# A change to a kernel

A Trainium2 kernel in raw Bass. Each change is traced through the code before it is run; then its result is given, and at the end why.

## The inputs

The reference program's inputs, by name, type and shape:

~~~text
x: float32 [16, 128, 256]
ctx_512: float32 [16, 128, 64]
L0_xattn_Wq: float32 [256, 256]
L0_xattn_Wkv_expand: float32 [512, 64]
L0_xattn_Wout: float32 [256, 256]
L0_ffn_gate_w: float32 [256, 32]
L0_ffn_w_gate: float32 [32, 256, 96]
L0_ffn_w_up: float32 [32, 256, 96]
L0_ffn_w_down: float32 [32, 96, 256]
~~~

## The kernel

This version passes the check below. Parts that the changes do not touch are left out, as marked.

~~~python
import itertools
from contextlib import ExitStack
import concourse.bass as bass
from concourse import mybir
F32 = mybir.dt.float32
BF16 = mybir.dt.bfloat16
I32 = mybir.dt.int32
ALU = mybir.AluOpType
ACT = mybir.ActivationFunctionType
ET = mybir.EngineType
AX_X = mybir.AxisListType.X
P = 128
NB, D = 16, 256
NH, HD = 16, 16
SEG, DIL = 64, 2
GR = SEG // DIL
NG = P // GR
PAIRS = D // 32
LAT = 64
NE, INTER, TOPK = 32, 96, 8
CAP = 2 * (NB * P * TOPK // NE)
XW = D + 2 * NE
QT = CAP // P
STRIDE = (QT + 1) * P
MAXB = NB * P * TOPK // P + NE
UN = 8
AHEAD = 3
TAB = MAXB + 2 * UN
LEAD = UN - 2
IDLE = 2 * UN + 2
XG_ROWS = NE * STRIDE + IDLE * P
SUMS = 4
Y_ROWS = NB * P + P
LOADS = (2, 2, 4, 4, 4)
LAST = (4, 4, 4, 2, 2)
GU = 2 * 2 * INTER
WX = GU + D
FAR = 65536.0
EPS = 1e-5
LOW = -87.3
FIRST_CONST = 4
B_CONST = FIRST_CONST + 23
N_CONST = 49
assert MAXB % UN == 0
class Steps:
    def __init__(self, sem, names):
        self.sem, self.names = sem, names.split()
    def at(self, tile, name):
        return len(self.names) * tile + self.names.index(name) + 1
def there(tile):
    return not isinstance(tile, int) or tile >= 0
ROOT = "veps"
def first_token(g):
    return SEG * (g // DIL) + g % DIL
def build(nc, x, ctx_in, wq, wkv, wout, gate_w, w_gate, w_up, w_down, out):
    stack = ExitStack()
    with stack:
        def sb(name, shape, dt=F32):
            return stack.enter_context(nc.sbuf_tensor(name, shape, dt))
        def sem(name):
            return stack.enter_context(nc.semaphore(name))
        xg = nc.dram_tensor("queues", (XG_ROWS, XW), F32).ap()
        sums = [nc.dram_tensor(f"sums{k}", (Y_ROWS, D), F32).ap() for k in range(SUMS)]
        bank = [stack.enter_context(nc.psum_tensor(f"bank{i}", [P, 512], F32)) for i in range(8)]
# ... lines 65 to 80 left out
        before = sb("before", [P, P], BF16)
# ... lines 82 to 160 left out
        xtT = sb("xtT", [P, 2, 2, P])
        th = sb("th", [P, 2, INTER])
        tg = sb("tg", [P, 2, INTER])
        hg = sb("hg", [P, 2, INTER])
        hT = sb("hT", [INTER, 2, P])
        wcol = sb("wcol", [P, UN, 2], I32)
        ys = sb("ys", [P, UN, D])
# ... lines 168 to 196 left out
        peH = Steps(sem("peH"), "count place table")
        dveH = Steps(sem("dveH"), "took nblk nblkb skipb cum past tp n n2 fe fx tg tw tx")
        peF = {n: sem(f"peF_{n}") for n in ("xT", "gu", "hT", "y")}
        actF = {n: sem(f"actF_{n}") for n in ("xT", "th", "y")}
        dveF = {n: sem(f"dveF_{n}") for n in ("w", "tg", "hg", "hT")}
        drained = sem("drained")
        paired = sem("paired")
# ... lines 204 to 222 left out
        def three_stages(eng, step, tables):
            def at(k, par):
                if isinstance(k, int):
                    step(*(t if 0 <= t < NB else None for t in (k, k - 1, k - 2)), par)
                else:
                    step(k, k - 1, k - 2, par)
# ... lines 229 to 237 left out
        def neighbours(engine, entries, most):
            return nc.values_load_multi_w_load_instructions(
                entries, engines=(engine,), min_val=0, max_val=most,
                skip_runtime_bounds_check_because="the tables hold rows and columns of these arrays only")[1]
        def pad_queues(eng, engine, first, last):
            for e0 in range(first, last, 8):
                rows = neighbours(engine, tab_p[0:1, e0:e0 + 8], NE * STRIDE - P)
                for r in rows:
                    eng.dma_start(xg[bass.ds(r, P), :], zeros[:, :]).then_inc(pad_zero, 16)
        def store(eng, b, first, last):
            for g in range(first, last):
                t0 = first_token(g)
                eng.dma_start(out[b, t0:t0 + DIL * (GR - 1) + 1:DIL, :],
                              fin[GR * g:GR * (g + 1), b % 4, :]).then_inc(stored[b % 4], 16)
        def partial(b, k):
            return wall[:, (b * SUMS + k) * D:(b * SUMS + k + 1) * D]
        def wait_partials(eng, b):
            eng.wait_ge(y_in[[b < end for end in itertools.accumulate(LOADS)].index(True)], 16 * SUMS)
        @block.sync
        def _(sp):
            def load_x(g, b0, b1, s):
                t0 = first_token(g)
                sp.dma_start(xs[GR * g:GR * (g + 1), b0:b1, :],
                             x[b0:b1, t0:t0 + DIL * (GR - 1) + 1:DIL, :].rearrange("b i d -> i b d")
                             ).then_inc(s, 16)
# ... lines 263 to 288 left out
            def load_block(t, s, row):
                sp.dma_start(xt[:, s, :], xg[bass.ds(row, P), :]).then_inc(xt_in[s], 16)
            def rows_of(first):
                return neighbours(ET.SP, tab_x[0:1, bass.ds(first, UN)], XG_ROWS - P)
            for t, row in zip((0, 1), rows_of(0)[LEAD:]):
                load_block(t, t, row)
            for t, row in zip(range(2, UN + 2), rows_of(UN)):
                if t >= UN:
                    sp.wait_ge(peF["xT"], t - UN + 1)
                    sp.wait_ge(dveF["w"], t - UN + 1)
                load_block(t, t % UN, row)
            with sp.Fori(0, rounds) as j:
                rows = rows_of(j * UN + 2 * UN)
                for u in range(UN):
                    t = j * UN + u
                    turned = sp.snap(t + 3)
                    sp.wait_ge(peF["xT"], turned)
                    sp.wait_ge(dveF["w"], turned)
                    load_block(t, (u + 2) % UN, rows[u])
            sp.wait_ge(drained, 1)
# ... lines 309 to 322 left out
        def _(pool):
            n = 0
            def put(op, *args, **kw):
                nonlocal n
                if n:
                    pool.wait_ge(consts, n)
                op(*args, **kw).then_inc(consts, 1)
                n += 1
            def mask_x(a, par):
                if isinstance(a, int) and a in (0, 2):
                    pool.wait_ge(x_in[a // 2], 16 * NG)
                    pool.wait_ge(ctx_loaded[a // 2], 16)
                if there(a - 2):
                    pool.wait_ge(peA.sem, peA.at(a - 2, "o"))
                pool.tensor_tensor(gm[:, par, :], xs[:, bass.ds(a, 1), :].rearrange("p a d -> p (a d)"),
                                   own[:, :], ALU.mult).then_inc(poolA.sem, 1)
                pool.tensor_copy(ct[:, par, 0:LAT], cs[:, bass.ds(a, 1), :].rearrange("p a d -> p (a d)")
                                 ).then_inc(poolA.sem, 1)
# ... lines 341 to 394 left out
            def root_r(k):
                pool.wait_ge(dveN.sem, dveN.at(k, "vr"))
                pool.tensor_tensor(rz[:, 1:2], ve[:, 1:2], power[:, 1:2], ALU.pow
                                   ).then_inc(poolN.sem, 2 if isinstance(k, int) and k >= NB else 1)
            def root_a(k):
                pool.wait_ge(dveN.sem, dveN.at(k, "va"))
                pool.tensor_tensor(rz[:, 0:1], ve[:, 0:1], power[:, 0:1], ALU.pow
                                   ).then_inc(poolN.sem, 2 if isinstance(k, int) and k < 2 else 1)
            def step(a, b, r, par):
                if isinstance(a, int) and a == 0:
                    mask_x(1, 1)
                    root_a(0)
                    late_constants()
                    pool.wait_ge(consts, n)
                if a is not None and not (isinstance(a, int) and a >= NB - 2):
                    mask_x(a + 2, par)
                if isinstance(a, int) and a == 1:
                    for u in range(UN):
                        if u >= SUMS:
# ... lines 414 to 422 left out
                if r is not None:
# ... lines 424 to 426 left out
                    for k in range(TOPK):
                        if k == 3 and not (isinstance(r, int) and r == NB - 1):
                            root_r(r + 3)
                        if k == 6 and not (isinstance(r, int) and r >= NB - 3):
                            root_a(r + 3)
                        pool.indirect_dma_start(
# ... lines 433 to 437 left out
            def touch(u, n):
                pool.tensor_tensor(pscrap[:, u:u + 1], ident[0:1, 0:1], ident[0:1, 1:2], ALU.add).then_inc(held, n)
# ... lines 440 to 443 left out
            with pool.Fori(0, rounds) as j:
                for u in range(UN):
                    if u == 0:
                        pool.wait_ge(held, j * UN + UN)
                    pool.wait_ge(y_out[(u - SUMS) % UN], 16 * (j + (1 if u < SUMS else 2)))
                    pool.wait_ge(actF["y"], j * UN + (u + 3))
                    touch(u, 1)
                    pool.indirect_dma_start(
# ... lines 452 to 466 left out
        def _(pe):
# ... lines 468 to 483 left out
            def scores(b, g, par):
                m = g // 2
                pe.matmul(pS[g % 2][:, :], identb[:, :],
                          causal[:, :].unsqueeze(1).to_broadcast([P, 4, P]),
                          start=True, stop=False)
                pe.matmul(pS[g % 2][:, :], qS[:, g % 2, m, :], kP[:, par, m, :, :],
                          start=False, stop=True).then_inc((peS if g < 2 else peB).sem, 1)
            def turn_probs(b, g, bank_read):
                exp_done = actB if g else actE
                pe.wait_ge(exp_done.sem, exp_done.at(b, f"e{g}"))
                if bank_read is not None:
                    pe.wait_ge(*bank_read)
                for q in range(4):
                    ins = pe.transpose(pT[g % 2][:, q * P:(q + 1) * P], pr[:, g % 2, q, :], ident[:, :])
                ins.then_inc(peB.sem, 1)
            def values(b, g, par):
                pe.wait_ge(actB.sem, actB.at(b, f"T{g}"))
                m, s = g // 2, g % 2
                for q in range(4):
                    ins = pe.matmul(pO[32 * q:32 * q + 32, m * P:(m + 1) * P],
                                    vX[:, par, 4 * m + q, 2 * s:2 * s + 2, :].rearrange("p a c -> p (a c)"),
                                    prT[:, s, q, :], start=(s == 0), stop=(s == 1),
                                    tile_position=(0, 32 * q))
                ins.then_inc(peB.sem, 1)
            def front(a, par, r=None):
                if there(a - 1):
                    pe.wait_ge(dveA.sem, dveA.at(a - 1, "scale"))
                    pe.wait_ge(actA.sem, actA.at(a - 1, "v"))
# ... lines 512 to 522 left out
            def step(a, b, r, par):
# ... lines 524 to 529 left out
                if b is not None:
                    if there(b - 1):
                        pe.wait_ge(dveY.sem, dveY.at(b - 1, "add"))
                    values(b, 0, pb)
# ... lines 534 to 542 left out
                    turn_probs(b, 1, None)
                if r is not None:
                    pe.wait_ge(dveN.sem, dveN.at(r + 2, "x2"))
                    for kk in range(2):
                        ins = pe.transpose(pX[:, D + kk * P:D + (kk + 1) * P], x2[:, par, kk * P:(kk + 1) * P],
                                           ident[:, :])
                    ins.then_inc(peR.sem, 1)
                if b is not None:
                    scores(b, 3, pb)
                    values(b, 1, pb)
                    turn_probs(b, 2, (actB.sem, actB.at(b, "T0")))
                if r is not None:
                    if a is not None:
                        pe.wait_ge(dveA.sem, dveA.at(a, "scale"))
                    pe.wait_ge(actX.sem, actX.at(r + 2, "r"))
                    for kk in range(2):
                        ins = pe.matmul(pA[:, 0:NE], xT[:, 1, kk, :], gw[:, kk, :],
                                        start=(kk == 0), stop=(kk == 1))
                    ins.then_inc(peR.sem, 1)
                if a is not None:
                    pe.wait_ge(actA.sem, actA.at(a, "cT"))
                    for m in range(2):
                        pe.matmul(pC[:, m * P:(m + 1) * P], wkvT[:, m * P:(m + 1) * P], cT[:, :],
                                  start=True, stop=True)
                    pe.matmul(pC[:, D:2 * D], cT[:, :], wkvT[:, D:2 * D], start=True, stop=True
                              ).then_inc(peA.sem, 1)
                if a is not None:
                    pe.wait_ge(dveN.sem, dveN.at(a, "x1"))
                    for kk in range(2):
                        ins = pe.transpose(pX[:, kk * P:(kk + 1) * P], x1[:, par, kk * P:(kk + 1) * P], ident[:, :])
                    ins.then_inc(peA.sem, 1)
                if b is not None:
                    values(b, 2, pb)
                if a is not None:
                    pe.wait_ge(actX.sem, actX.at(a, "a"))
                if a is not None:
                    for m in range(2):
                        for kk in range(2):
                            ins = pe.matmul(pX[:, m * P:(m + 1) * P], wqT[:, kk, m * P:(m + 1) * P],
                                            xT[:, 0, kk, :], start=(kk == 0), stop=(kk == 1))
                    ins.then_inc(peA.sem, 1)
                if r is not None:
                    pe.wait_ge(dveR.sem, dveR.at(r, "pickb"))
                    pe.matmul(pA[:, NE:2 * NE], before[:, :], pickb[:, :], start=True, stop=False)
                    pe.matmul(pA[:, NE:2 * NE], onesb[:, :], seen[:, :], start=False, stop=True
                              ).then_inc(peR.sem, 1)
                if b is not None:
                    turn_probs(b, 3, (actB.sem, actB.at(b, "T1")))
                if a is not None:
                    pe.wait_ge(dveK, a + 1)
                    pe.wait_ge(actA.sem, actA.at(a, "q"))
                    scores(a, 0, par)
                if a is not None and not (isinstance(a, int) and a == NB - 1):
                    front(a + 1, 1 - par, r)
                if b is not None:
                    values(b, 3, pb)
                if b is not None:
                    pe.wait_ge(dveB.sem, dveB.at(b, "rX"))
                    for m in range(2):
                        ins = pe.transpose(pO[:, D + m * P:D + (m + 1) * P],
                                           rX[:, 8 * m:8 * m + 8, :].rearrange("p h c -> p (h c)"), ident[:, :])
                    ins.then_inc(peB.sem, 1)
                if a is not None:
                    if b is not None:
                        pe.wait_ge(actB.sem, actB.at(b, "e3"))
                    scores(a, 1, par)
                if b is not None:
                    pe.wait_ge(dveB.sem, dveB.at(b, "oT"))
                    for kk in range(2):
                        ins = pe.matmul(pO[:, D:2 * D], oT[:, kk, :], woT[:, kk, :],
                                        start=(kk == 0), stop=(kk == 1))
                    ins.then_inc(peB.sem, 1)
            front(0, 0)
            pe.wait_ge(consts, B_CONST)
            def tables():
                pe.wait_ge(dveR.sem, dveR.at(NB - 1, "seen"))
                pe.wait_ge(actB.sem, actB.at(NB - 1, "T3"))
                pe.matmul(pW[0:NE, NE:NE + 1], seen[:, :], onesb[:, 0:1], start=True, stop=True
                          ).then_inc(peH.sem, 1)
                pe.wait_ge(dveH.sem, dveH.at(0, "skipb"))
                pe.matmul(pW[0:NE, NE + 1:NE + 2], upto[:, :], nblkb[:, :], start=True, stop=True)
                pe.matmul(pW[0:1, 96:96 + NE], took[:, :], ident[0:NE, 0:NE], start=True, stop=True)
                pe.matmul(pW[0:1, 130:131], nblkb[:, :], onesb[0:NE, 0:1], start=True, stop=True
                          ).then_inc(peH.sem, 1)
                pe.wait_ge(dveH.sem, dveH.at(0, "n"))
                pe.matmul(pW[0:1, 140:140 + TAB], onesb[0:NE, 0:1], past[:, :], start=True, stop=True)
                pe.matmul(pW[0:1, 326:326 + TAB], skipb[:, :], past[:, :], start=True, stop=True
                          ).then_inc(peH.sem, 1)
                pe.wait_ge(dveH.sem, dveH.at(0, "tx"))
            three_stages(pe, step, tables)
            pe.wait_ge(experts_loaded, 16 * 3 * (NE // 8))
            rounds = pe.value_load(tab_n[0:1, 0:1], min_val=1, max_val=MAXB // UN)
            def block_T(t, u, j):
                s = u % UN
                pe.wait_ge(xt_in[s], 16 * (j + (u // UN + 1)))
                if there(t - 2):
                    pe.wait_ge(actF["xT"], t - 1)
                for kk in range(2):
                    ins = pe.transpose(bank[u % 2][:, kk * P:(kk + 1) * P],
                                       xt[:, s, kk:D:2], ident[:, :])
                ins.then_inc(peF["xT"], 1)
            def gu(t, u, e):
                pe.wait_ge(actF["xT"], t + 1)
                if there(t - 2):
                    pe.wait_ge(dveF["hg"], t - 1)
                for kk in range(2):
                    ins = pe.matmul(bank[2 + u % 2][:, 0:2 * INTER].rearrange("p (g i) -> p g i", g=2),
                                    xtT[:, u % 2, kk, :],
                                    wall[:, bass.ds(e, GU)].rearrange(
                                        "p (g k i) -> p g k i", g=2, k=2)[:, :, kk, :],
                                    start=(kk == 0), stop=(kk == 1))
                ins.then_inc(peF["gu"], 1)
            def turn_h(t, u):
                pe.wait_ge(dveF["hg"], t + 1)
                pe.transpose(bank[4 + u % 2][0:INTER, 0:P], hg[:, u % 2, :], ident[:, :]
                             ).then_inc(peF["hT"], 1)
            def down(t, u, e):
                pe.wait_ge(dveF["hT"], t + 1)
                pe.wait_ge(actF["y"], t + 1)
                pe.matmul(bank[6 + u % 2][:, 0:D], hT[:, u % 2, :], wall[0:INTER, bass.ds(e, WX)][:, GU:WX],
                          start=True, stop=True).then_inc(peF["y"], 1)
            for t in range(3):
                block_T(t, t, 0)
            last_two = [nc.alloc_register(ET.PE, f"last_two{u}") for u in range(2)]
            carried = [bass.RuntimeValue.of_register_unchecked(r).with_bounds(min_val=0, max_val=(NE - 1) * WX) for r in last_two]
            for t, e in zip((0, 1), neighbours(ET.PE, tab_g[0:1, LEAD:UN], (NE - 1) * WX)):
                pe.reg_mov(last_two[t], e)
                gu(t, t, e)
            turn_h(0, 0)
            with pe.Fori(0, rounds) as j:
                e = neighbours(ET.PE, tab_g[0:1, bass.ds(j * UN + UN, UN)], (NE - 1) * WX)
                for u in range(UN):
                    t = j * UN + u
                    block_T(t + 3, u + 3, j)
                    gu(t + 2, u, e[u])
                    turn_h(t + 1, u + 1)
                    down(t, u, e[u - 2] if u >= 2 else carried[u])
                for u in range(2):
                    pe.reg_mov(last_two[u], e[UN - 2 + u])
            for b in range(NB):
                ps = bank[b % 8]
                if b >= 8:
                    pe.wait_ge(actC, b - 7)
                wait_partials(pe, b)
                pe.matmul(ps[:, 0:D], ident[:, :], partial(b, 2), start=True, stop=False)
                pe.wait_ge(paired, b + 1)
                pe.matmul(ps[:, 0:D], ident[:, :], pair_y[:, b % 4, :], start=False, stop=False)
                pe.wait_ge(pooled, b + 1)
                pe.matmul(ps[:, 0:D], ident[:, :], pair_z[:, b % 4, :], start=False, stop=True).then_inc(peC, 1)
        @block.scalar
        def _(act):
            act.dma_start(pr[:, 0, :, :].rearrange("p a b -> p (a b)").rearrange("p (m d) -> p m d", m=2),
                          wq.rearrange("(m p) d -> p m d", p=P)).then_inc(small_loaded, 16)
            act.dma_start(pr[:, 1, :, :].rearrange("p a b -> p (a b)").rearrange("p (m d) -> p m d", m=2),
                          wout.rearrange("(m p) d -> p m d", p=P)).then_inc(small_loaded, 16)
            act.dma_start(prT[:, 0, 0:2, :].rearrange("p a b -> p (a b)").rearrange("p (m l) -> p m l", m=4),
                          wkv.rearrange("(m p) l -> p m l", p=P)).then_inc(small_loaded, 16)
            act.dma_start(gw[:, :, :], gate_w.rearrange("(k p) e -> p k e", p=P)).then_inc(small_loaded, 16)
            act.wait_ge(consts, FIRST_CONST)
            act.wait_ge(wt_ps, 1)
            act.copy(wqT[:, :, :].rearrange("p a b -> p (a b)"), bank[4][:, :]).then_inc(wt_sb, 1)
            act.copy(woT[:, :, :].rearrange("p a b -> p (a b)"), bank[5][:, :]).then_inc(wt_sb, 1)
            act.copy(wkvT[0:LAT, :], bank[6][0:LAT, :]).then_inc(wt_sb, 1)
            def exps(b, g):
                max_done = dveB if g else dveM
                act.wait_ge(max_done.sem, max_done.at(b, f"m{g}"))
                for q in range(4):
                    hd = 8 * (g // 2) + 2 * q + g % 2
                    ins = act.activation(pr[:, g % 2, q, :], pS[g % 2][:, q * P:(q + 1) * P], ACT.Exp,
                                         bias=nmax[:, 4 * g + q:4 * g + q + 1], accum_out=den[:, hd:hd + 1])
                ins.then_inc((actB if g else actE).sem, 1)
            def probs_T(b, g):
                act.wait_ge(peB.sem, peB.at(b, f"T{g}"))
                act.copy(prT[:, g % 2, :, :].rearrange("p a b -> p (a b)"), pT[g % 2][:, :]).then_inc(actB.sem, 1)
            def flat2(t):
                return t.rearrange("p a b -> p (a b)")
            def exps_A(a):
                act.wait_ge(dveA.sem, dveA.at(a, "sub"))
                act.activation(flat2(eA[:, :, :]), flat2(sA[:, :, :]), ACT.Exp, scale=float(HD) ** -0.5
                               ).then_inc(actA.sem, 1)
            def turned_context(a):
                act.wait_ge(peA.sem, peA.at(a, "cT"))
                act.copy(cT[:, :], pC[:, 0:P]).then_inc(actA.sem, 1)
            def step(a, b, r, par):
                if b is not None:
                    exps(b, 1)
                    probs_T(b, 0)
                    probs_T(b, 1)
                    exps(b, 2)
                if r is not None:
                    act.wait_ge(peR.sem, peR.at(r, "x2T"))
                    act.copy(xT[:, 1, :, :].rearrange("p a b -> p (a b)"), pX[:, D:2 * D]
                             ).then_inc(actX.sem, 1 if a is not None else 2)
                if isinstance(a, int) and a == 0:
                    act.wait_ge(consts, B_CONST)
                if b is not None:
                    probs_T(b, 2)
                if a is not None:
                    act.wait_ge(peA.sem, peA.at(a, "x1T"))
                    act.copy(xT[:, 0, :, :].rearrange("p a b -> p (a b)"), pX[:, 0:D]
                             ).then_inc(actX.sem, 1 if r is not None else 2)
                if b is not None:
                    exps(b, 3)
                if r is not None:
                    act.wait_ge(dveR.sem, dveR.at(r, "clamp"))
                    act.activation(er[:, :], lc[:, :], ACT.Exp).then_inc(actR.sem, 1)
                if a is not None:
                    act.wait_ge(dveK, a + 1)
                    act.copy(vX[:, par, :, 0:4:3, :],
                             pC[:, D:2 * D].rearrange("p (j s c) -> p j s c", s=2, c=HD)).then_inc(actA.sem, 1)
                    act.wait_ge(peA.sem, peA.at(a, "q"))
                    for s in range(2):
                        ins = act.activation(flat2(qS[:, s, :, :]), pX[:, 0:D], ACT.Copy, scale=qmask[:, s:s + 1])
                    ins.then_inc(actA.sem, 1)
                if b is not None:
                    probs_T(b, 3)
                if a is not None and not (isinstance(a, int) and a == NB - 1):
                    turned_context(a + 1)
                if a is not None:
                    exps(a, 0)
                if b is not None:
                    act.wait_ge(peB.sem, peB.at(b, "rT"))
                    act.copy(flat2(rT[:, :, :]), pO[:, D:2 * D]).then_inc(actB.sem, 1)
                if a is not None and not (isinstance(a, int) and a == NB - 1):
                    exps_A(a + 1)
            turned_context(0)
            exps_A(0)
            three_stages(act, step, lambda: None)
            act.wait_ge(dveH.sem, dveH.at(0, "tp"))
            pad_queues(act, ET.Activation, NE // 2, NE)
            act.wait_ge(dveH.sem, dveH.at(0, "tx"))
            rounds = act.value_load(tab_n[0:1, 0:1], min_val=1, max_val=MAXB // UN)
            def block_T(t, u):
                act.wait_ge(peF["xT"], t + 1)
                if there(t - 2):
                    act.wait_ge(peF["gu"], t - 1)
                act.copy(xtT[:, u % 2, :, :].rearrange("p a b -> p (a b)"), bank[u % 2][:, 0:D]
                         ).then_inc(actF["xT"], 1)
            def tanh(t, u):
                act.wait_ge(peF["gu"], t + 1)
                if there(t - 2):
                    act.wait_ge(dveF["tg"], t - 1)
                act.activation(th[:, u % 2, :], bank[2 + u % 2][:, 0:INTER], ACT.Tanh, scale=0.5
                               ).then_inc(actF["th"], 1)
            def y(t, u):
                act.wait_ge(peF["y"], t + 1)
                act.wait_ge(dveF["w"], t + 1)
                act.activation(ys[:, u, :], bank[6 + u % 2][:, 0:D], ACT.Copy,
                               scale=wcol[:, u, 0:1].bitcast(F32)).then_inc(actF["y"], 1)
            for k in range(2):
                act.copy(spare[0:1, k:k + 1], tab_n[0:1, 0:1]).then_inc(actF["y"], 1)
            for t in range(3):
                block_T(t, t)
            for t in range(2):
                tanh(t, t)
            with act.Fori(0, rounds) as j:
                for u in range(UN):
                    t = j * UN + u
                    block_T(t + 3, u + 3)
                    tanh(t + 2, u)
                    y(t, u)
            b = 0
            for c, n in enumerate(LAST):
                for i in range(n):
                    if b >= 4:
                        act.wait_ge(stored[b % 4], 16 * NG * (b // 4))
                    act.wait_ge(dveC[c].sem, dveC[c].at(0, "r"))
                    act.activation(fin[:, b % 4, :], bank[b % 8][:, 0:D], ACT.Identity,
                                   bias=nb[:, c % 2, i:i + 1], scale=rs[:, c % 2, i:i + 1]).then_inc(actC, 1)
                    b += 1
                    act.wait_ge(actC, b)
                    store(act, b - 1, 0, 2)
        @block.vector
        def _(dve):
            def hold(k=0):
                return dve.memset(scrap[0:1, k:k + 1], 0.0)
            def stats(steps, t, names, i, src):
                dve.bn_stats(st6[:, i, :], src).then_inc(steps.sem, 1)
                dve.wait_ge(steps.sem, steps.at(t, names[0]))
                hold()
                dve.bn_aggr(mv[:, i, :], st6[:, i, :]).then_inc(steps.sem, 1)
            def variance(i0, i1):
                n = slice(i0, i1)
                var = mv[:, n, 1:2].rearrange("p n o -> p (n o)")
                return dve.tensor_scalar(ve[:, n], var, EPS, None, ALU.add)
            def scaled(dst, src, i):
                return dve.tensor_scalar(dst, src, mv[:, i, 0:1], rz[:, i:i + 1], ALU.subtract, ALU.mult)
            def xrow(t):
                return xs[:, bass.ds(t, 1), 0:D].rearrange("p t d -> p (t d)")
            def flat2(t):
                return t[:, :, :].rearrange("p a b -> p (a b)")
            def maxes(b, g):
                scores_done, steps = (peB if g > 1 else peS), (dveB if g else dveM)
                dve.wait_ge(scores_done.sem, scores_done.at(b, f"S{g}"))
                dve.tensor_reduce(nmax[:, 4 * g:4 * g + 4],
                                  pS[g % 2][:, :].rearrange("p (h k) -> p h k", h=4),
                                  AX_X, ALU.max, negate=True).then_inc(steps.sem, 1)
            def shifted_scores(a):
                dve.wait_ge(peA.sem, peA.at(a, "s"))
                scr = pA[:, D:2 * D].rearrange("p (j k) -> p j k", j=PAIRS)
                dve.tensor_reduce(mA[:, :], scr, AX_X, ALU.max).then_inc(dveA.sem, 1)
                dve.wait_ge(dveA.sem, dveA.at(a, "max"))
                dve.tensor_tensor(sA[:, :, :], scr, mA[:, :].unsqueeze(2).to_broadcast([P, PAIRS, GR]),
                                  ALU.subtract).then_inc(dveA.sem, 1)
            def turn_x(a, par):
                dve.wait_ge(poolA.sem, poolA.at(a, "gm"))
                dve.transpose(gT[:, :], gm[:, par, :]).then_inc(dveA.sem, 1)
            def keys(a, par):
                dve.wait_ge(peA.sem, peA.at(a, "kv"))
                for q in range(4):
                    rows = slice(32 * q, 32 * q + 32)
                    ins = dve.tensor_copy(kP[rows, par, :, q, :], pC[rows, 0:D].rearrange("p (m k) -> p m k", m=2))
                ins.then_inc(dveK, 1)
            def step(a, b, r, par):
                if a is not None:
                    A, s = (lambda name: dveA.at(a, name)), dveA.sem
                if b is not None:
                    B, v = (lambda name: dveB.at(b, name)), dveB.sem
                if r is not None:
                    R, t = (lambda name: dveR.at(r, name)), dveR.sem
                if b is not None:
                    maxes(b, 1)
                if a is not None:
                    dve.wait_ge(actA.sem, actA.at(a, "e"))
                    dve.tensor_reduce(dA[:, :], eA[:, :, :], AX_X, ALU.add).then_inc(s, 1)
                    dve.wait_ge(s, A("sum"))
                    dve.reciprocal(rA[:, :], dA[:, :]).then_inc(s, 1)
                    dve.transpose(flat2(eAT), flat2(eA)).then_inc(s, 1)
                if r is not None:
                    dve.wait_ge(peB.sem, peB.at(r, "y"))
                    dve.tensor_tensor(yB[:, :], pO[:, D:2 * D], x1[:, par, :], ALU.add).then_inc(dveY.sem, 1)
                    dve.wait_ge(dveY.sem, dveY.at(r, "add"))
                    stats(dveY, r, ("stats",), 1, yB[:, :])
                    dve.wait_ge(dveY.sem, dveY.at(r, "aggr"))
                    variance(1, 2).then_inc(dveN.sem, 1)
                if b is not None:
                    maxes(b, 2)
                if r is not None:
                    dve.wait_ge(poolN.sem, poolN.at(r + 2, "r"))
                    if there(r - 2):
                        dve.wait_ge(scattered[par], 16 * TOPK // 2 * (r - par))
                        dve.wait_ge(kept, r - 1)
# ... lines 885 to 899 left out
                if a is not None:
                    dve.wait_ge(poolN.sem, poolN.at(a, "a"))
                    scaled(x1[:, par, :], oA[:, :], 0).then_inc(dveN.sem, 1)
                if a is not None and not (isinstance(a, int) and a == NB - 1):
                    turn_x(a + 1, 1 - par)
                if a is not None and r is None:
                    if a == 0:
                        dve.wait_ge(consts, B_CONST)
                    keys(a, par)
                if r is not None:
                    if isinstance(r, int) and r == 0:
                        dve.wait_ge(consts, N_CONST)
                    dve.wait_ge(peR.sem, peR.at(r, "lg"))
                    lg = pA[:, 0:NE]
                    dve.tensor_reduce(top[:, :], lg, AX_X, ALU.max).then_inc(t, 1)
                    dve.wait_ge(t, R("top"))
                    dve.tensor_scalar(lc[:, :], lg, top[:, 0:1], LOW, ALU.subtract, ALU.max).then_inc(t, 1)
                    dve.wait_ge(t, R("clamp"))
                    hold()
                    dve.max(m8[:, :], lc[:, :]).then_inc(t, 1)
                    dve.wait_ge(t, R("m8"))
                    hold()
                    dve.match_replace(lr[:, :], m8[:, :], lc[:, :], 1.0).then_inc(t, 1)
                    dve.wait_ge(t, R("mr"))
                    dve.tensor_scalar(pickb[:, :], lr[:, :], 0.5, None, ALU.is_gt).then_inc(t, 1)
                    if a is not None:
                        keys(a, par)
                    dve.wait_ge(t, R("pickb"))
                    dve.tensor_scalar(x2[:, par, D + NE:XW].bitcast(I32), ones32[:, :], row0[:, bass.ds(r, 1)],
                                      None, ALU.mult).then_inc(t, 1)
                    dve.wait_ge(actR.sem, actR.at(r, "e"))
                    dve.scalar_tensor_tensor(ew[:, :], er[:, :], 1.0, pickb[:, :], ALU.mult, ALU.mult,
                                             accum_out=es[:, :]).then_inc(t, 1)
                    dve.wait_ge(t, R("ew"))
                    dve.reciprocal(ri[:, :], es[:, :]).then_inc(t, 1)
                if r is not None:
                    dve.wait_ge(peR.sem, peR.at(r, "pos"))
                    pos = pA[:, NE:2 * NE]
                    dve.scalar_tensor_tensor(away[:, :], pos, -1.0, ufar[:, :], ALU.mult, ALU.add).then_inc(t, 1)
                    dve.scalar_tensor_tensor(fits[:, :], pos, float(CAP), pickb[:, :], ALU.is_lt, ALU.mult
                                             ).then_inc(t, 1)
                    dve.wait_ge(t, R("fits"))
                    dve.scalar_tensor_tensor(x2[:, par, D:D + NE],
                                             ew[:, :], ri[:, 0:1], fits[:, :], ALU.mult, ALU.mult).then_inc(t, 1)
                    dve.tensor_tensor(seen[:, :], seen[:, :], pickb[:, :], ALU.add).then_inc(t, 1)
                    dve.tensor_tensor(away[:, :], away[:, :], fits[:, :], ALU.mult).then_inc(t, 1)
                    dve.wait_ge(t, R("near8"))
                    hold()
                    dve.max(near[:, :], away[:, :]).then_inc(t, 1)
                if b is not None:
                    dve.wait_ge(actB.sem, actB.at(b, "e3"))
                    dve.reciprocal(rden[:, :], den[:, :]).then_inc(v, 1)
                    dve.wait_ge(v, B("inv"))
                    dve.tensor_copy(rX[:, :, :], rden[:, :].unsqueeze(2).to_broadcast([P, NH, HD])).then_inc(v, 1)
                if a is not None:
                    maxes(a, 0)
                if r is not None:
                    dve.wait_ge(t, R("near"))
                    dve.tensor_scalar(xidx[:, par, :], near[:, :], -1.0, FAR, ALU.mult, ALU.add).then_inc(t, 1)
                if a is not None and not (isinstance(a, int) and a == NB - 1):
                    shifted_scores(a + 1)
                if b is not None:
                    dve.wait_ge(actB.sem, actB.at(b, "rT"))
                    dve.tensor_tensor(flat2(oT), pO[:, 0:D], flat2(rT), ALU.mult).then_inc(v, 1)
            turn_x(0, 0)
            shifted_scores(0)
            def tables():
                H, s = (lambda name: dveH.at(0, name)), dveH.sem
                dve.wait_ge(peH.sem, peH.at(0, "count"))
                dve.tensor_scalar(took[:, :], pW[0:NE, NE:NE + 1], float(CAP), None, ALU.min).then_inc(s, 1)
                dve.wait_ge(s, H("took"))
                dve.tensor_scalar(junk[:, :], thr[:, :], took[:, 0:1], 0.0, ALU.is_lt, ALU.add,
                                  accum_out=nblk[:, :]).then_inc(s, 1)
                dve.wait_ge(s, H("nblk"))
                dve.tensor_copy(nblkb[:, :], nblk[:, :]).then_inc(s, 1)
                dve.tensor_scalar(skipb[:, :], nblk[:, :], -1.0, float(STRIDE // P), ALU.mult, ALU.add).then_inc(s, 1)
                dve.wait_ge(peH.sem, peH.at(0, "place"))
                dve.tensor_copy(cum[:, :], pW[0:NE, NE + 1:NE + 2]).then_inc(s, 1)
                dve.wait_ge(s, H("cum"))
                dve.tensor_scalar(past[:, :], blk[:, :], cum[:, 0:1], None, ALU.is_ge).then_inc(s, 1)
                dve.tensor_tensor(tab_p[0:1, :], pW[0:1, 96:96 + NE], eoff[0:1, :], ALU.add).then_inc(s, 1)
                dve.tensor_scalar(tjunk[:, :], blk[0:1, 0:MAXB:UN], pW[0:1, 130:131], 0.0, ALU.is_lt, ALU.add,
                                  accum_out=rnds[:, :]).then_inc(s, 1)
                dve.wait_ge(s, H("n"))
                dve.tensor_scalar(tab_n[0:1, :], rnds[:, :], 1.0, None, ALU.max).then_inc(s, 1)
                dve.wait_ge(peH.sem, peH.at(0, "table"))
                dve.tensor_scalar(tab_f[0:1, 0, :], pW[0:1, 140:140 + TAB], float(NE - 1), None, ALU.min
                                  ).then_inc(s, 1)
                dve.tensor_tensor(tab_f[0:1, 1, :], pW[0:1, 326:326 + TAB], blk[0:1, :], ALU.add).then_inc(s, 1)
                dve.wait_ge(s, H("fe"))
                for tab, first, times, plus in ((tab_g, LEAD, WX, 0), (tab_w, LEAD, 1, D)):
                    dve.tensor_scalar(tab[0:1, first:first + TAB], tab_f[0:1, 0, :], float(times), float(plus),
                                      ALU.mult, ALU.add).then_inc(s, 1)
                dve.wait_ge(s, H("fx"))
                dve.tensor_scalar(tab_x[0:1, LEAD:LEAD + TAB], tab_f[0:1, 1, :], float(P), None, ALU.mult
                                  ).then_inc(s, 1)
            three_stages(dve, step, tables)
            dve.wait_ge(dveH.sem, dveH.at(0, "tx"))
            rounds = dve.value_load(tab_n[0:1, 0:1], min_val=1, max_val=MAXB // UN)
            def weights(t, u, j, column):
                dve.wait_ge(xt_in[u % UN], 16 * (j + (u // UN + 1)))
                dve.wait_ge(y_out[u % UN], 16 * (j + (u // UN + 1)))
                pair = xt[:, u % UN, bass.ds(column, NE + 1)][:, 0:NE + 1:NE].bitcast(I32)
                dve.tensor_scalar(wcol[:, u % UN, :], pair, 0, None, ALU.bitwise_or).then_inc(dveF["w"], 1)
            def gate(t, u):
                if there(t - 2):
                    dve.wait_ge(peF["hT"], t - 1)
                dve.wait_ge(actF["th"], t + 1)
                ps = bank[2 + u % 2]
                dve.scalar_tensor_tensor(tg[:, u % 2, :], th[:, u % 2, :], 1.0, ps[:, 0:INTER], ALU.add, ALU.mult
                                         ).then_inc(dveF["tg"], 1)
                dve.wait_ge(dveF["tg"], t + 1)
                dve.scalar_tensor_tensor(hg[:, u % 2, :], tg[:, u % 2, :], 0.5, ps[:, INTER:2 * INTER],
                                         ALU.mult, ALU.mult).then_inc(dveF["hg"], 1)
            def h_T(t, u):
                dve.wait_ge(peF["hT"], t + 1)
                dve.tensor_copy(hT[:, u % 2, :], bank[4 + u % 2][0:INTER, 0:P]).then_inc(dveF["hT"], 1)
            for t, column in zip((0, 1), neighbours(ET.DVE, tab_w[0:1, 0:UN], D + NE - 1)[LEAD:]):
                weights(t, t, 0, column)
            for t in range(2):
                gate(t, t)
            h_T(0, 0)
            with dve.Fori(0, rounds) as j:
                columns = neighbours(ET.DVE, tab_w[0:1, bass.ds(j * UN + UN, UN)], D + NE - 1)
                for u in range(UN):
                    t = j * UN + u
                    weights(t + 2, u + 2, j, columns[u])
                    gate(t + 2, u)
                    h_T(t + 1, u + 1)
            for u in range(UN):
                dve.wait_ge(xt_in[u], rounds * 16 + (32 if u < 2 else 16))
                hold(2 + u)
            for u in range(UN):
                dve.wait_ge(y_out[u], rounds * 16 + 16)
                ins = hold(2 + UN + u)
            ins.then_inc(drained, 1)
            def pairs_of(b):
                wait_partials(dve, b)
                if b >= 4:
                    dve.wait_ge(peC, b - 3)
                dve.tensor_tensor(pair_y[:, b % 4, :], partial(b, 0), partial(b, 1), ALU.add).then_inc(paired, 1)
            ends = list(itertools.accumulate(LAST))
            for b in range(2):
                pairs_of(b)
            added = 2
            for c, n in enumerate(LAST):
                C, s = (lambda name: dveC[c].at(0, name)), dveC[c].sem
                first = ends[c] - n
                for i in range(n):
                    if added < NB:
                        pairs_of(added)
                        added += 1
                    dve.wait_ge(peC, first + i + 1)
                    stats(dveC[c], 0, (f"s{i}",), i, bank[(first + i) % 8][:, 0:D])
                dve.wait_ge(s, C(f"a{n - 1}"))
                variance(0, n).then_inc(s, 1)
                dve.wait_ge(poolG, c + 1)
                if c >= 2:
                    dve.wait_ge(actC, ends[c - 2])
                dve.scalar_tensor_tensor(nb[:, c % 2, 0:n], mv[:, 0:n, 0:1].rearrange("p n o -> p (n o)"), -1.0,
                                         rz[:, 0:n], ALU.mult, ALU.mult).then_inc(s, 1)
                dve.tensor_copy(rs[:, c % 2, 0:n], rz[:, 0:n]).then_inc(s, 1)
_INS = ["x", "ctx_512", "L0_xattn_Wq", "L0_xattn_Wkv_expand", "L0_xattn_Wout", "L0_ffn_gate_w",
        "L0_ffn_w_gate", "L0_ffn_w_up", "L0_ffn_w_down"]
def kernel(**inputs):
    import numpy as np
    import concourse.bacc as bacc
    from concourse.bass_utils import run_bass_kernel_spmd
    nc = bacc.Bacc("TRN2", target_bir_lowering=False, num_devices=1)
    arrays, args = {}, []
    for name in _INS:
        a = np.ascontiguousarray(inputs[name])
        arrays[f"in_{name}"] = a
        args.append(nc.dram_tensor(f"in_{name}", a.shape, mybir.dt.from_np(a.dtype), kind="ExternalInput").ap())
    out = nc.dram_tensor("out_0", (NB, P, D), F32, kind="ExternalOutput").ap()
    build(nc, *args, out)
    r = run_bass_kernel_spmd(nc, [arrays], core_ids=[0])
    return r.results[0]["out_0"]
~~~

## The check

Each version is built for the chip and then run in the instruction-level simulator with its race detector on. The run must end, and the outputs must be finite and agree with the reference within bounds. A version can fail by a data race, a semaphore race, a deadlock, NaN or inf, wrong values, a read of memory that it has not written, or a refusal by the build. The simulator fills memory that was never written with NaN and refuses most reads of bytes that still belong to an earlier tile. The race detector takes semaphore waits and drains, with what follows from them, as order. Queue order serves between TensorE's matmuls and transposes, except in the row-tile case below; on another engine it does not order a compute instruction's write after an earlier compute instruction's read, whatever the distance. It also counts as data races, when nothing orders them, two engines on one PSUM bank and 32-partition quadrant, reads included; two matmuls from different row tiles of one tiling mode into one bank and quadrant; and two Pool instructions in which different Q7 cores both read or both write the same 16 partitions, the cores being counted from each operand's start partition. A wait on an engine's compute instruction covers its earlier compute instructions. Most reads of SBUF or PSUM bytes last written under another tensor's name are refused, padding included.

## Change 1, to the kernel above

~~~diff
--- before.py
+++ after.py
@@ -635,7 +635,7 @@
             def block_T(t, u, j):
                 s = u % UN
                 pe.wait_ge(xt_in[s], 16 * (j + (u // UN + 1)))
-                if there(t - 2):
+                if isinstance(t, int) and t >= 2:
                     pe.wait_ge(actF["xT"], t - 1)
                 for kk in range(2):
                     ins = pe.transpose(bank[u % 2][:, kk * P:(kk + 1) * P],
@@ -643,8 +643,6 @@
                 ins.then_inc(peF["xT"], 1)
             def gu(t, u, e):
                 pe.wait_ge(actF["xT"], t + 1)
-                if there(t - 2):
-                    pe.wait_ge(dveF["hg"], t - 1)
                 for kk in range(2):
                     ins = pe.matmul(bank[2 + u % 2][:, 0:2 * INTER].rearrange("p (g i) -> p g i", g=2),
                                     xtT[:, u % 2, kk, :],
@@ -658,7 +656,6 @@
                              ).then_inc(peF["hT"], 1)
             def down(t, u, e):
                 pe.wait_ge(dveF["hT"], t + 1)
-                pe.wait_ge(actF["y"], t + 1)
                 pe.matmul(bank[6 + u % 2][:, 0:D], hT[:, u % 2, :], wall[0:INTER, bass.ds(e, WX)][:, GU:WX],
                           start=True, stop=True).then_inc(peF["y"], 1)
             for t in range(3):
@@ -774,19 +771,14 @@
             rounds = act.value_load(tab_n[0:1, 0:1], min_val=1, max_val=MAXB // UN)
             def block_T(t, u):
                 act.wait_ge(peF["xT"], t + 1)
-                if there(t - 2):
-                    act.wait_ge(peF["gu"], t - 1)
                 act.copy(xtT[:, u % 2, :, :].rearrange("p a b -> p (a b)"), bank[u % 2][:, 0:D]
                          ).then_inc(actF["xT"], 1)
             def tanh(t, u):
                 act.wait_ge(peF["gu"], t + 1)
-                if there(t - 2):
-                    act.wait_ge(dveF["tg"], t - 1)
                 act.activation(th[:, u % 2, :], bank[2 + u % 2][:, 0:INTER], ACT.Tanh, scale=0.5
                                ).then_inc(actF["th"], 1)
             def y(t, u):
                 act.wait_ge(peF["y"], t + 1)
-                act.wait_ge(dveF["w"], t + 1)
                 act.activation(ys[:, u, :], bank[6 + u % 2][:, 0:D], ACT.Copy,
                                scale=wcol[:, u, 0:1].bitcast(F32)).then_inc(actF["y"], 1)
             for k in range(2):
@@ -1002,8 +994,6 @@
                 pair = xt[:, u % UN, bass.ds(column, NE + 1)][:, 0:NE + 1:NE].bitcast(I32)
                 dve.tensor_scalar(wcol[:, u % UN, :], pair, 0, None, ALU.bitwise_or).then_inc(dveF["w"], 1)
             def gate(t, u):
-                if there(t - 2):
-                    dve.wait_ge(peF["hT"], t - 1)
                 dve.wait_ge(actF["th"], t + 1)
                 ps = bank[2 + u % 2]
                 dve.scalar_tensor_tensor(tg[:, u % 2, :], th[:, u % 2, :], 1.0, ps[:, 0:INTER], ALU.add, ALU.mult
~~~

### Trace

1. The diff, in order.
   - PE `block_T`: the wait on `actF["xT"]` (t-1) stays only for integer t. It guards banks 0/1.
   - PE `gu`: the wait on `dveF["hg"]` (t-1) is gone. It guards banks 2/3.
   - PE `down`: the wait on `actF["y"]` (t+1) is gone. It guards banks 6/7.
   - ACT `block_T`: the wait on `peF["gu"]` (t-1) is gone. It guards `xtT[:, u % 2]`.
   - ACT `tanh`: the wait on `dveF["tg"]` (t-1) is gone. It guards `th`.
   - ACT `y`: the wait on `dveF["w"]` (t+1) is gone. It guards `wcol` and `ys`.
   - DVE `gate`: the wait on `peF["hT"]` (t-1) is gone. It guards `hg`.

2. PE `block_T` in the loop. Block n writes bank n%2, last read by ACT's copy of block n-2, so `actF["xT"]` >= n-1 is needed. At t=0,u=0, block 3 needs 2, and the prologue's `gu(1)` has executed `pe.wait_ge(actF["xT"], t + 1)`, value 2. At t=5, block 8 needs 7, and `gu(6)` of the trip before waited for 7. The last trip has the same offsets. Block 2 of the prologue is an integer and keeps its wait for 1. Closed by the preceding `gu`.

3. PE `gu`. Does `gu(2)` overwrite bank 2 while `gate(0)` reads it? The prologue's `turn_h(0, 0)` waits for `dveF["hg"]` >= 1, exactly the removed value. In the middle, `gu(7)` at t=5 needs 6; `turn_h(5)`, at t=4, waited for 6. ACT's `tanh` read of that bank precedes the gate through `actF["th"]`. No conflict there.

4. PE `down`. Block t writes bank 6+t%2, read earlier by `y(t-2)`. In the same trip `gu(t+2)` waits for `actF["xT"]` >= t+3, the copy of block t+2. ACT issues that copy in trip t-1, after `y(t-2)` in trip t-2. The check lets a wait on an engine's compute instruction cover its earlier compute instructions. For t=2: `gu(4)` waits for 5, the copy of block 4 made in trip 1, after `y(0)`. The two seed increments of `actF["y"]` only adjust counts that Pool still uses. Ordered.

5. ACT `block_T`, loop first. Block n overwrites xtT slot n%2, read by `gu(n-2)`. It waits for `peF["xT"]` >= n+1. Block 3: PE issued `gu(1)` before transpose 3, so the wait covers it. Block 8: `gu(6)` is in trip 4 and transpose 8 in trip 5. The Trainium skill's TensorE page states that matmuls start and complete in program order, so the loop is covered.

6. ACT `block_T`, prologue. Does the same argument hold for block 2? PE runs `for t in range(3): block_T(t, t, 0)`, and only afterwards `gu(0)` and `gu(1)`. ACT runs `for t in range(3): block_T(t, t)`. Its block 2 writes `xtT[:, 2 % 2, ...]`, slot 0, after only `act.wait_ge(peF["xT"], 3)`. That value comes from the third transpose, which precedes `gu(0)` on PE. The removed line applied, as `there(0)` is true, and asked for `peF["gu"]` >= 1.

7. Can anything else order these two? `gu(0)` reads slot 0 after `actF["xT"]` >= 1, satisfied by ACT's copy 0, not requiring or excluding copy 2. PE transpose 2 waits for `actF["xT"]` >= 1 as well, which adds nothing about `gu(0)`. ACT reaches `peF["gu"]` only in `tanh(0)`, after all three copies. Thus neither `gu(0)` before copy 2 nor the reverse is enforced: a PE read and an ACT write of the same xtT bytes are unordered. If copy 2 lands first, block 0 uses block 2's rows.

8. ACT `tanh`. `tanh(2)` waits for `peF["gu"]` >= 3; `gu(2)` follows `turn_h(0)`, which waited for hg 1, hence `gate(0)` finished reading `th`. Later trips keep these offsets.

9. ACT `y`. `y(t)` waits for `peF["y"]` >= t+1; `down(t)` waited for `dveF["hT"]` >= t+1; DVE issued `weights(t)` before `h_T(t)`. That chain also carries the `y_out` wait guarding `ys`. For t=0, `weights(0)` precedes `h_T(0, 0)`. Covered.

10. DVE `gate`. `gate(2)` overwrites hg slot 0; `h_T(0, 0)` already waited for `peF["hT"]` >= 1. At t=5, `gate(7)` follows `h_T(5)`, which waited for 6. Redundant removal.

11. Weighing. Six removals are implied by remaining waits. The ACT prologue copy of block 2 is not, and it executes once on every run whatever `rounds` is. No wait lost its incrementer, so no hang arises. Wrong values are possible on some schedules, while the missing order exists on all of them; a data race on `xtT` slot 0 is the expected first failure.

Verdict before the run: it fails with a data race (chance of passing: 3 in 100).

### Result

The version failed with a data race.

~~~text
RaceCondition: Single-core race (core 0)
WRITE(xtT) without proper synchronization with prior op READ(xtT) which is PE instruction #2009, but this WRITE is only synchronized with PE instructions through #2008.
Prior Instruction I-2421 :  PE Matmult out=[dt.float32@bank2_set:[[512, 128], [1, 192]]] in=[dt.float32@wall_set:R[PE_tmp_2419][[20480, 128], [192, 2], [1, 96]], dt.float32@xtT_set:[[512, 128], [1, 128]]] start_tensor_calc=True stop_tensor_calc=False tile_size=(128, 128) tile_position=(0, 0) 
Current Instruction I-3420 : ACT TensorCopy wait:S[peF_xT]>=3 out=[dt.float32@xtT_set:[[512, 128], [1, 256]]] in=[dt.float32@bank0_set:[[512, 128], [1, 256]]]  update:S[actF_xT]++1
~~~

## Trying a fix

Steps 6 and 7 found it: READ #2009, I-2421, is `gu(0)`'s first matmul on `xtT`; WRITE I-3420 is ACT's copy 2, whose `peF_xT` wait for 3 reaches only #2008. Restoring `peF["gu"]` >= 1 for integer `t` supplies the order; loop copies need nothing.

~~~diff
--- before.py
+++ after.py
@@ -772,4 +772,6 @@
             def block_T(t, u):
                 act.wait_ge(peF["xT"], t + 1)
+                if isinstance(t, int) and t >= 2:
+                    act.wait_ge(peF["gu"], t - 1)
                 act.copy(xtT[:, u % 2, :, :].rearrange("p a b -> p (a b)"), bank[u % 2][:, 0:D]
                          ).then_inc(actF["xT"], 1)
~~~

Copy 2 now follows `gu(0)`, whose increment comes with its second matmul, so both reads are covered. No cycle arises: `gu(0)` needs only `actF["xT"]` >= 1, and PE's transpose 2 needs the same. In the loop, transpose t+3 follows `gu(t+1)` on PE. The remaining risk is a second race among the other removals; `h_T`, `turn_h` and the `gu` wait on `actF["xT"]` appear to cover each, including reuse of `tg`. Chance of passing: 93 in 100.

The patched version passed the check.

The run confirms that waiting for `gu(0)` before ACT's copy 2 cures the fault, with no other race reported; the patched version was not run on a chip. Only the prologue part of one removal is given back, so copy 2 may no longer overlap `gu(0)`. The other removals passed together, and none was tested alone.

## Why change 1 failed

The check's rule decides: a wait on an engine's compute instruction covers that instruction and its earlier compute instructions, never a later one. Before the change, `if there(t - 2): act.wait_ge(peF["gu"], t - 1)` protected slot 0. A chip is exposed too: the Trainium skill's architecture page calls unsynced concurrent access to the same memory a real hazard. If the copy lands first, expert block 0 is computed from block 2's rows. Not run.

The trace in hindsight. Step 6 decided it, by separating the prologue's issue order from the loop order that step 5 had accepted; step 7 excluded any indirect order. Both hold. The patched version restores only the ACT prologue wait, so its pass agrees with steps 2 to 5 and 8 to 10 on the other six removals and on the loop part of this one. The wrong values that step 11 called possible on some schedules were not observed in a run.

To carry over. When a cross-engine wait is dropped because another wait that stays seems to imply it, list the producer's issue order separately for the prologue and the loop. Here the third transpose came before `gu(0)`, while every loop transpose came after the `gu` it had to cover.
